# A change to a kernel

A Trainium2 kernel in raw Bass. Each change is traced through the code before it is run; then its result is given, and at the end why.

## The inputs

From the reference program:

~~~python
kernel_name = 'mk_sandwich_d1_jaxref_r2_9a5a61'
~~~

The reference program's inputs, by name, type and shape:

~~~text
L0_attn_x: float32 [2, 4096, 512]
L0_attn_w_qkv: float32 [1536, 512]
L0_attn_w_proj: float32 [512, 512]
L0_attn_b_proj: float32 [512]
L0_ffn_Wq: float32 [512, 512]
L0_ffn_Wk: float32 [512, 512]
L0_ffn_Wv: float32 [512, 512]
L0_ffn_Wqa: float32 [512, 64]
L0_ffn_Wqb: float32 [64, 512]
L0_ffn_Wka: float32 [512, 64]
L0_ffn_Wkb: float32 [64, 512]
L0_ffn_Wg1a: float32 [512, 16]
L0_ffn_Wg1b: float32 [16, 512]
L0_ffn_bg1: float32 [512]
L0_ffn_Wg2a: float32 [512, 16]
L0_ffn_Wg2b: float32 [16, 512]
L0_ffn_bg2: float32 [512]
L0_ffn_We: float32 [512, 4]
L0_ffn_Wga: float32 [512, 64]
L0_ffn_Wgb: float32 [64, 512]
L0_ffn_norm_w: float32 [64]
L0_ffn_Wo: float32 [512, 512]
~~~

## The kernel

This version passes the check below. Parts that the changes do not touch are left out, as marked.

~~~python
import concourse.bass as bass
from concourse import mybir
from contextlib import ExitStack
BATCH, SEQ, C = 2, 4096, 512
P = 128
KT = C // P
TILES = SEQ // P
GT = 4
GROUPS = TILES // GT
H1, D1 = 16, 32
H2, D2 = 8, 64
PAIRS = H2 // 2
NEXP = 4
REGION = 13316
PATHS = 1 + NEXP
LORA, GLR = 64, 16
ROW_G, ROW_ONE = LORA, LORA + 2 * GLR
HALF = P // 2
NORMALIZER = 16.0
EPS = 1e-5
EPS_Z = 1.1920928955078125e-07
W_SCALE = 64.0
QZ_SCALE = 64.0
TINY = 1e-30
LS_SCALE = 16.0
S_SCALE = 8.0
REGION2 = 13056
ACT_SET_LN_EXP = 6
CONSTS = {}
_at = 0
for _name, _n in (("ident", P), ("causal", P), ("centred", P), ("halves", 2), ("blocks", P),
                  ("score", NEXP), ("one_rows", 1),
                  ("take_low", 1), ("take_high", 1)):
    CONSTS[_name] = (_at, _at + _n)
    _at += _n
N_CONSTS = _at
L_COLS = 2 * P + NEXP
def sandwich_kernel(nc, x_d, wqkv_d, wproj_d, bproj_d, wb_d, wl_d, ws_d, wo_d, nw_d, consts_d, out_d):
    f32, f16 = mybir.dt.float32, mybir.dt.float16
    ALU = mybir.AluOpType
    ACT = mybir.ActivationFunctionType
    X = mybir.AxisListType.X
    q_d = nc.dram_tensor("q_cols", [BATCH * TILES, P, KT * P], f32, kind="Internal").ap()
# ... lines 44 to 48 left out
    with ExitStack() as ctx:
        def sb(name, *shape, dt=f32):
            return ctx.enter_context(nc.sbuf_tensor(name, [P, *shape], dt))
# ... lines 52 to 62 left out
        def const(name):
            a, b = CONSTS[name]
            return cst[:, a:b]
        ident, causal, centred, halves = const("ident"), const("causal"), const("centred"), const("halves")
        blocks, score, one_rows = const("blocks"), const("score"), const("one_rows")
# ... lines 68 to 73 left out
        cursor = [0, 0]
        def cut(*shape, own=0, dt=f32):
            n = 1
            for k in shape:
                n *= k
            words = n // 2 if dt == f16 else n
            a = (region, region2)[own][:, cursor[own]:cursor[own] + words]
            cursor[own] += words
            if dt == f16:
                a = a.bitcast(f16)
            if len(shape) == 1:
                return a
            names = "abcd"[:len(shape)]
            return a.rearrange(f"p ({' '.join(names)}) -> p {' '.join(names)}", **dict(zip(names, shape)))
# ... lines 88 to 91 left out
        k16 = cut(2, C, dt=f16)
        assert cursor[0] <= REGION, cursor
        cursor[0] = 0
        moment = cut(KT, C)
        ctxT = cut(KT, P)
        cursor[0] = 2 * GT * C
        w_in = cut(KT, 2 * C)
        cursor[0] = 2 * GT * C
        mix_f = cut(KT, C)
        cursor[0] = 0
        qz, xn = cut(C), cut(2, C, dt=f16)
        xnT, qz16 = cut(2, KT, P, dt=f16), cut(2, KT, P, dt=f16)
        logit_s, lowf = cut(4), cut(2, P)
        low = cut(4, P, dt=f16)
        gch = cut(3 * C)
        logsig = cut(3, C)
        ls16 = gch[:, 0:2 * C].bitcast(f16).rearrange("p (x a b) -> p x a b", x=2, a=2)
        v, vm = cut(2, C), cut(NEXP, C)
        ep1, em1, ep2, em2 = cut(C), cut(C), cut(C), cut(C)
        q1g, k1g, q2g, k2g = ep1, em1, ep2, em2
        kd = cut(C)
        q1T, k1T, q2T, k2T = cut(PAIRS, P), cut(PAIRS, P), cut(PAIRS, P), cut(PAIRS, P)
        assert cursor[0] <= REGION, cursor
        qm = cut(NEXP, PAIRS, P, own=1)
        am1, am2 = cut(2, PAIRS, P, own=1), cut(2, PAIRS, P, own=1)
        state = cut(PAIRS, PATHS, P, own=1)
        carry = cut(PAIRS, PATHS, D2, own=1)
# ... lines 119 to 155 left out
        psum = ctx.enter_context(nc.psum_tensor("psum", [P, 8, 512], f32))
        bank = [psum[:, i, :] for i in range(8)]
        bank16 = [x.bitcast(f16) for x in bank]
        sems = {}
        def S(name):
            if name not in sems:
                sems[name] = ctx.enter_context(nc.semaphore(name))
            return sems[name]
        CREDITS = {
# ... lines 165 to 179 left out
        def cur(n):
            return n + 2
        def prev(n):
            return n + 1
        def loads(n, p):
            return (n - p) * 8 + 16
        def wait_alone(eng, sem, value):
            eng.wait_ge(sem, value)
            eng.nop(nofuse=True)
        def whole(ap):
            return ap.rearrange("p a b -> p (a b)")
        def batches(eng):
            return eng.Fori(0, BATCH)
# ... lines 193 to 195 left out
            def load_tile(u, slot):
                sp.dma_start(x4[:, slot, :], x_t[bass.ds(u, 1), :, :].rearrange("a p c -> (a p) c")).then_inc(S(f"x4{slot}_in"), 16)
            def load(j, p):
                sp.dma_start(xb[:, p, :], x_p[bass.ds(j, 1), p, :, :].rearrange("a p c -> (a p) c")).then_inc(S(f"xb{p}_in"), 16)
                sp.dma_start(qb[:, p, :, :].rearrange("p a b -> p (a b)"),
                             q_p[bass.ds(j, 1), p, :, :].rearrange("a p c -> (a p) c")).then_inc(S(f"qb{p}_in"), 16)
            def store(j, p):
                wait_alone(sp, S("out_ok"), cur(j * 2 + p))
                sp.dma_start(out_p[bass.ds(j, 1), p, :, :].rearrange("a p c -> (a p) c"), ob[:, p, :]).then_inc(S(f"out{p}"), 16)
# ... lines 205 to 237 left out
        def _(pe):
# ... lines 239 to 242 left out
            def mm3(out, lhs, rhs, start, stop):
                mm(out, lhs(0), rhs(0), start=start, stop=False)
                mm(out, lhs(0), rhs(1), start=False, stop=False)
                return mm(out, lhs(1), rhs(0), start=False, stop=stop)
            def den(n, p, ahead=True):
                pe.wait_ge(S(f"qb{p}_in"), loads(n, p))
                if ahead:
                    pe.wait_ge(S("carry_ok"), n)
                for g in range(KT):
                    last = mm(bank[3][:, g * P:(g + 1) * P], kden[:, g, :], qb[:, p, g, :], start=True, stop=True)
                last.then_inc(S("den_pe"), 1)
            def y_mm(n):
                pe.wait_ge(S("qz_ok"), cur(n))
                mm(bank[3], ones16[0:HALF, :], bias16[0:HALF, :], start=True, stop=False)
                for g in range(KT):
                    last = mm3(bank[3], lambda x: qz16[:, x, g, :], lambda x: mix[:, x, g, :], False, g == KT - 1)
                last.then_inc(S("y_pe"), 1)
# ... lines 260 to 278 left out
            def label_bc(n):
                pe.wait_ge(S("labi_ok"), cur(n))
                pe.wait_ge(S("am1_ok"), prev(n))
                mm(bank[0][:, 0:P], ones16[:, :], lab_i[:, :], start=True, stop=True).then_inc(S("rx_pe"), 1)
            def second(out, which, k):
                if which == 1:
                    return mm(out, low[:, 1, :], ws[:, 0, k, :], start=True, stop=True)
                h = slice(0, LORA) if which < 3 else slice(LORA, P)
                mm(out, low[:, which, :], ws[:, 0, k, :], start=True, stop=False)
                return mm(out, low[h, which, :], ws[h, 1, k, :], start=False, stop=True)
            def gates(n):
                pe.wait_ge(S("low_ok"), cur(n))
                pe.wait_ge(S("low0_ok"), cur(n))
                pe.wait_ge(S("am1_ok"), prev(n))
                pe.wait_ge(S("am2_ok"), prev(n))
                for k, which in ((0, 1), (1, 1), (2, 0)):
                    last = second(bank[4 + k], which, k)
                last.then_inc(S("g_pe"), 1)
            def wide(n, where, w0, done):
                for g in range(KT):
                    last = mm3(bank[where], lambda x: xnT[:, x, g, :], lambda x: wb[:, x, g, w0:w0 + C], g == 0, g == KT - 1)
                last.then_inc(S(done), 1)
            def project_v(n):
                pe.wait_ge(S("carry1_ok"), prev(n))
                wide(n, 1, 2 * C, "v_pe")
            def project_k2(n):
                pe.wait_ge(S("v_ok"), cur(n))
                second(bank[1], 3, 4).then_inc(S("k2_pe"), 1)
            def project_k(n):
                pe.wait_ge(S("mb_ok"), cur(n))
                for g in range(KT):
                    mm3(bank[0], lambda x: xnT[:, x, g, :], lambda x: wb[:, x, g, C:2 * C], g == 0, g == KT - 1)
            def project_q(n):
                pe.wait_ge(S("ls_ok"), cur(n))
                second(bank[4], 2, 3)
                wide(n, 5, 0, "q1_pe")
            def cumulate(n):
                pe.wait_ge(S("lsl_ok"), cur(n))
                pe.wait_ge(S("same_ok"), cur(n))
                pe.wait_ge(S("hm_ok"), cur(n))
                pe.wait_ge(S("kd_ok"), cur(n))
                pe.wait_ge(S("carry_ok"), prev(n))
                for gate, weights, done in ((0, centred16[:, :], "cum1_pe"), (1, same_d[:, :], "cum_pe")):
                    mm(bank[1 + gate], weights, ls16[:, 0, gate, :], start=True, stop=False)
                    mm(bank[1 + gate], weights, ls16[:, 1, gate, :], start=False, stop=True).then_inc(S(done), 1)
            def half_sums(n):
                pe.wait_ge(S("e1_ok"), cur(n))
                for pr in range(PAIRS):
# ... lines 327 to 333 left out
            def transposes(n):
                pe.wait_ge(S("sil_ok"), cur(n))
                for src, where, ready in ((q1g, 5, "q1g_ok"), (k1g, 0, "k1g_ok"), (q2g, 4, "q2g_ok"), (k2g, 6, "k2g_ok")):
                    pe.wait_ge(S(ready), cur(n))
                    for g in range(PAIRS):
                        last = nc.tensor.transpose(bank[where][:, g * P:(g + 1) * P], src[:, g * P:(g + 1) * P], ident)
                    last.then_inc(S("tr_pe"), 1)
            def scores(n, path):
                kT, qT, where, k_ready, q_ready = ((k1T, q1T, (0, 5), "k1T_ok", "q1T_ok"), (k2T, q2T, (4, 6), "k2T_ok", "q2T_ok"))[path]
                pe.wait_ge(S(q_ready), cur(n))
                pe.wait_ge(S(k_ready), cur(n))
                for pr in range(PAIRS):
                    for odd in range(2):
                        h = slice(odd * D2, odd * D2 + D2)
                        last = mm(bank[where[odd]][:, pr * P:(pr + 1) * P], kT[h, pr, :], qT[h, pr, :], start=True, stop=True)
                last.then_inc(S("a_pe"), 1)
            def state_products(n, p, ahead):
                pe.wait_ge(S("vm_ok"), cur(n))
                pe.wait_ge(S("exs_ok"), cur(n))
                for pr in range(PAIRS):
                    mm(bank[1][:, pr * P:(pr + 1) * P], k1g[:, pr * P:(pr + 1) * P], v[:, p, pr * P:(pr + 1) * P], start=True, stop=True)
                pe.wait_ge(S("e2_ok"), cur(n))
                if ahead:
                    pe.wait_ge(S("x1_ok"), cur(n + 1))
                for pr in range(PAIRS):
                    for odd in range(2):
                        h = 2 * pr + odd
                        last = mm(psum[odd * D2:odd * D2 + D2, 2 + pr // 2, (pr % 2) * 256:(pr % 2) * 256 + 256],
                                  k2g[:, h * D2:(h + 1) * D2], vm[:, :, h * D2:(h + 1) * D2], start=True, stop=True)
                last.then_inc(S("u_pe"), 1)
            def inter(n):
                pe.wait_ge(S("out_ok"), prev(n))
                pe.wait_ge(S("state_ok"), cur(n))
                pe.wait_ge(S("qm_ok"), cur(n))
                for pr in range(PAIRS):
                    for path in range(PATHS):
                        q = q1T[:, pr, :] if path == 0 else qm[:, path - 1, pr, :]
                        last = mm(bank[7][:, pr * P:(pr + 1) * P], q, state[:, pr, path, :],
                                  start=(pr == 0 and path == 0), stop=False, skip_group_check=True)
                last.then_inc(S("inter_pe"), 1)
            def intra(n, p):
                pe.wait_ge(S("am_ok"), cur(n))
                for pr in range(PAIRS):
                    for odd in range(2):
                        h = 2 * pr + odd
                        last = mm(bank[7][:, h * D2:(h + 1) * D2], am1[:, odd, pr, :], v[:, p, h * D2:(h + 1) * D2],
                                  start=False, stop=True, skip_group_check=True)
                last.then_inc(S("o_pe"), 1)
            def og_transpose(n):
                pe.wait_ge(S("og_ok"), cur(n))
                for g in range(KT):
                    for part in range(2):
                        at = (part * KT + g) * P
                        last = nc.tensor.transpose(bank16[7][:, at:at + P], og16[:, part, g * P:(g + 1) * P], ident16[:, :])
                last.then_inc(S("og_pe"), 1)
            def out_mm(n):
                pe.wait_ge(S("ogT_ok"), cur(n))
                for g in range(KT):
                    last = mm3(bank[7], lambda x: ogT[:, x, g, :], lambda x: wo[:, x, g, :], g == 0, g == KT - 1)
                last.then_inc(S("wo_pe"), 1)
            def step(n, p, front=True, back=True, ahead=True):
                m, mp = n - 1, 1 - p
                if front:
                    low_rank(n)
                    project_v(n)
                    gates(n)
                    project_k2(n)
                    label_bc(n)
                if back:
                    inter(m)
                    intra(m, mp)
                if ahead:
                    den(n + 1, mp)
                if front:
                    project_k(n)
                    project_q(n)
                if back:
                    og_transpose(m)
                if front:
                    cumulate(n)
                if back:
                    out_mm(m)
                if front:
                    half_sums(n)
                if ahead:
                    y_mm(n + 1)
                if front:
                    transposes(n)
# ... lines 422 to 438 left out
                def keys(g, p, t):
                    u = g * GT + t
                    pe.wait_ge(S("xT4_full"), cur(u))
                    pe.wait_ge(S("kl_ok"), prev(u))
                    for k in range(KT):
                        last = mm3(bank[2], lambda x: xT4[:, p, x, k, t * P:(t + 1) * P], lambda x: wqk[:, x, k, C:2 * C],
                                   k == 0, k == KT - 1)
                    last.then_inc(S("k_pe"), 1)
                def queries(g, p, m):
                    if m == 0:
                        pe.wait_ge(S("xT4_full"), g * GT + GT + 1)
                    pe.wait_ge(S("q_read"), g * KT + m + 1)
                    for k in range(KT):
                        last = mm3(bank[3], lambda x: wqk[:, x, k, m * P:(m + 1) * P], lambda x: xT4[:, p, x, k, :],
                                   k == 0, k == KT - 1)
                    last.then_inc(S("q_pe"), 1)
                def moments(g, p, t, first, final):
                    pe.wait_ge(S("kl_ok"), cur(g * GT + t))
                    for j in range(KT):
                        for x, y_, begins, ends in ((0, 0, True, False), (0, 1, False, False), (1, 0, False, True)):
                            last = mm(bank[4 + j], xn8[:, p * GT + t, x * C + j * P:x * C + (j + 1) * P], k16[:, y_, :],
                                      start=first and begins, stop=final and ends, skip_group_check=True)
                    last.then_inc(S("moment_pe"), 1)
                def group(g, p, first=False, ahead=True):
                    for t in range(GT):
                        keys(g, p, t)
                        if ahead:
                            transpose4(g + 1, 1 - p, t)
                        queries(g, p, t)
                        moments(g, p, t, first and t == 0, not ahead and t == GT - 1)
# ... lines 469 to 505 left out
        def _(act):
# ... lines 507 to 511 left out
            for k in range(KT):
                act.wait_ge(S(f"wqk{k}_in"), 16)
                ac(wqk[:, 0, k, :], w_in[:, k, :], ACT.Copy, scale=W_SCALE).then_inc(S("wqk_high"), 1)
            act.wait_ge(S("setup"), 1)
            def rstd_of(n, k, src, eps):
                ac(junk[:, :], src, ACT.Square, accum_out=ss[:, k, :]).then_inc(S(f"ss{k}_ok"), 1)
                act.wait_ge(S(f"ss{k}_ok"), n + 1)
                ac(lnv[:, k, :], ss[:, k, :], ACT.Ln, bias=eps[:, :], scale=1.0 / C).then_inc(S(f"lnv{k}_ok"), 1)
                act.wait_ge(S(f"lnv{k}_ok"), n + 1)
                ac(rstd[:, k, :], lnv[:, k, :], ACT.Exp, scale=-0.5).then_inc(S(f"rstd{k}"), 1)
            def to_cols(n, dst, where, k, done):
                act.wait_ge(S("tr_pe"), n * 4 + 2 + k)
                ac(dst.rearrange("p a b -> p (a b)"), bank[where], ACT.Copy).then_inc(S(done), 1)
            def ahead_centre(n, p):
                act.wait_ge(S(f"xb{p}_in"), loads(n, p))
                ac(junk[:, :], xb[:, p, :], ACT.Copy, scale=1.0 / C, accum_out=xmean[:, :]).then_inc(S("xmean_ok"), 1)
                act.wait_ge(S("xmean_ok"), n + 1)
                ac(xb[:, p, :], xb[:, p, :], ACT.Identity, bias=xmean[:, :], scale=-1.0).then_inc(S("xc_ok"), 1)
            def ahead_norm1(n):
                act.wait_ge(S("y_pe"), cur(n))
                rstd_of(n, 0, bank[3], eps_y)
            def ahead_norm2(n, p):
                act.wait_ge(S("x1_ok"), cur(n))
                rstd_of(n, 1, x1[:, p, :], zero_eps)
                act.wait_ge(S("rstd1"), n + 1)
                act.wait_ge(S("t_pe"), prev(n))
                ac(xn[:, 0], x1[:, p, :], ACT.Copy, scale=rstd[:, 1, :]).then_inc(S("xnh_ok"), 1)
            def ahead_full(n, p):
                act.wait_ge(S("t_pe"), cur(n))
                act.wait_ge(S("q1_pe"), prev(n))
                ac(xnT.rearrange("p x a b -> p (x a b)"), bank16[7], ACT.Copy).then_inc(S("xnT_ok"), 1)
                ac(x1[:, p, :], x1[:, p, :], ACT.Identity, bias=xmean[:, :]).then_inc(S("x1m_ok"), 1)
            def ahead_z(n):
                act.wait_ge(S("den_pe"), cur(n))
                ac(bank[3], bank[3], ACT.Ln, bias=eps_z[:, :]).then_inc(S("zln_ok"), 1)
                act.wait_ge(S("zln_ok"), n + 1)
                ac(bank[3], bank[3], ACT.Exp, scale=-1.0).then_inc(S("z_ok"), 1)
            def front_low(n):
                act.wait_ge(S("low_pe"), cur(n))
                act.wait_ge(S("low_ok"), prev(n))
                ac(lowf[:, 0, :], bank[7][:, 0:P], ACT.Identity, bias=one_rows, scale=1.0 / (W_SCALE * S_SCALE))
                ac(lowf[:, 1, :], bank[7][:, P:2 * P], ACT.Copy, scale=1.0 / (W_SCALE * S_SCALE)).then_inc(S("low1_ok"), 1)
                ac(logit_s, bank[7][:, 2 * P:2 * P + NEXP], ACT.Copy, scale=1.0 / W_SCALE).then_inc(S("low0_ok"), 1)
            def front_router(n):
                act.wait_ge(S("ldiff_ok"), n + 1)
                ac(lexp[:, :], ldiff[:, :], ACT.Exp, accum_out=lsum[:, :]).then_inc(S("lexp_ok"), 1)
            def front_gates(n, part):
                if part == 1:
                    act.wait_ge(S("abs_ok"), cur(n))
                    ac(gch, gch, ACT.Exp, scale=-1.0).then_inc(S("ex_ok"), 1)
                    act.wait_ge(S("ex_ok"), cur(n))
                    ac(gch, gch, ACT.Ln, bias=1.0).then_inc(S("ln_ok"), 1)
                    return
                act.wait_ge(S("g_pe"), cur(n))
                act.wait_ge(S("ls_ok"), prev(n))
                ac(gch, psum[:, 4:7, :].rearrange("p a b -> p (a b)"), ACT.Abs).then_inc(S("abs_ok"), 1)
            def front_sig_high(n):
                act.wait_ge(S("ls_ok"), cur(n))
                ac(ls16[:, 0].rearrange("p a b -> p (a b)"), logsig[:, 0:2, :].rearrange("p a b -> p (a b)"), ACT.Copy,
                   scale=LS_SCALE).then_inc(S("lsh_ok"), 1)
            def front_sig(n):
                ac(logsig[:, 2, :], logsig[:, 2, :], ACT.Exp).then_inc(S("sig_ok"), 1)
            def front_v(n, p):
                act.wait_ge(S("v_pe"), cur(n))
                ac(v[:, p, :], bank[1], ACT.Copy, scale=1.0 / W_SCALE).then_inc(S("v_ok"), 1)
            def front_ke(n):
                act.wait_ge(S("kd_ok"), cur(n))
                ac(kd, kd, ACT.Exp).then_inc(S("ke_ok"), 1)
            def front_exps(n):
                act.wait_ge(S("cum1_pe"), cur(n))
                act.wait_ge(S("tr_pe"), n * 4 + 1)
                act.wait_ge(S("u_pe"), prev(n))
                ac(ep1, bank[1], ACT.Exp, scale=1.0 / LS_SCALE)
                ac(em1, bank[1], ACT.Exp, scale=-1.0 / LS_SCALE).then_inc(S("e1_ok"), 1)
                act.wait_ge(S("cum_pe"), cur(n))
                ac(ep2, bank[2], ACT.Exp, scale=1.0 / LS_SCALE)
                ac(em2, bank[2], ACT.Exp, scale=-1.0 / LS_SCALE).then_inc(S("e2_ok"), 1)
            def front_exs(n, p):
                act.wait_ge(S("sum_pe"), cur(n))
                act.wait_ge(S("state_ok"), prev(n))
                ac(exs[:, p, :, :, :].rearrange("p a b c -> p (a b c)"), bank[1][:, 0:PAIRS * 10], ACT.Exp,
                   scale=1.0 / LS_SCALE).then_inc(S("exs_ok"), 1)
            def front_transposed(n):
                act.wait_ge(S("inter_pe"), prev(n))
                act.wait_ge(S("a_pe"), n * 2 + 1)
                to_cols(n, q1T, 5, 0, "q1T_ok")
                to_cols(n, k1T, 0, 1, "k1T_ok")
            def front_transposed2(n):
                act.wait_ge(S("qm_ok"), prev(n))
                to_cols(n, q2T, 4, 2, "q2T_ok")
                to_cols(n, k2T, 6, 3, "k2T_ok")
            def back_square(n):
                act.wait_ge(S("o_pe"), cur(n))
                act.wait_ge(S("og_ok"), prev(n))
                ac(osq[:, :], bank[7], ACT.Square).then_inc(S("osq_ok"), 1)
            def back_rms(n):
                act.wait_ge(S("oms_ok"), n + 2)
                ac(oln[:, :], oms[:, :], ACT.Ln, bias=zero_eps[:, :], scale=1.0 / D2).then_inc(S("oln_ok"), 1)
                act.wait_ge(S("oln_ok"), n + 1)
                ac(ors[:, :], oln[:, :], ACT.Exp, scale=-0.5).then_inc(S("ors_ok"), 1)
            def back_og(n):
                act.wait_ge(S("og_pe"), cur(n))
                act.wait_ge(S("wo_pe"), prev(n))
                ac(ogT[:, :, :, :].rearrange("p x a b -> p (x a b)"), bank16[7], ACT.Copy).then_inc(S("ogT_ok"), 1)
            def back_norm3(n):
                act.wait_ge(S("wo_pe"), cur(n))
                rstd_of(n, 2, bank[7], eps_scaled)
            def step(n, p, front=True, back=True, ahead=True):
                m = n - 1
                if front:
                    front_low(n)
                    front_v(n, p)
                    front_gates(n, 0)
                    front_router(n)
                    front_gates(n, 1)
                    front_ke(n)
                if ahead:
                    ahead_z(n + 1)
                if back:
                    back_square(m)
                if front:
                    front_sig_high(n)
                if back:
                    back_rms(m)
                if front:
                    front_sig(n)
                if back:
                    back_og(m)
                if front:
                    front_exps(n)
                if back:
                    back_norm3(m)
                if front:
                    front_exs(n, p)
                if ahead:
                    ahead_centre(n + 1, 1 - p)
                    ahead_norm1(n + 1)
                if front:
                    front_transposed(n)
# ... lines 651 to 656 left out
            with batches(act) as b:
                def norm_tile(u):
                    act.wait_ge(S("xmv_ok"), u + 1)
                    ac(lnv1[:, :], mv1[:, 1:2], ACT.Ln, bias=zero_eps[:, :]).then_inc(S("xlnv_ok"), 1)
                    act.wait_ge(S("xlnv_ok"), u + 1)
                    ac(rstd1[:, :], lnv1[:, :], ACT.Exp, scale=-0.5).then_inc(S("xrstd_ok"), 1)
                def full4(g, p, t):
                    act.wait_ge(S("xT4_pe"), cur(g * GT + t))
                    ac(xT4[:, p, :, :, t * P:(t + 1) * P].rearrange("p x k c -> p (x k) c"),
                       bank16[t % 2].rearrange("p (k c) -> p k c", k=2 * KT), ACT.Copy).then_inc(S("xT4_full"), 1)
                def key_high(u):
                    act.wait_ge(S("k_pe"), cur(u))
                    act.wait_ge(S("moment_pe"), prev(u))
                    act.wait_ge(S("kacc_ok"), prev(u))
                    ac(k16[:, 0, :], bank[2], ACT.Relu).then_inc(S("kh_ok"), 1)
                def query(g, m):
                    if m == 0:
                        act.wait_ge(S("q4_out"), g * (16 * GT) + 1)
                    act.wait_ge(S("q_pe"), g * KT + m + 2)
                    ac(q4[:, :, m, :], bank[3].rearrange("p (t c) -> p t c", t=GT), ACT.Relu,
                       scale=1.0 / W_SCALE).then_inc(S("q_read"), 1)
                def high(u, slot, moments_before=None):
                    act.wait_ge(S("xf_ok"), cur(u))
                    if moments_before is not None:
                        act.wait_ge(S("moment_pe"), prev(moments_before))
                    ac(xn8[:, slot, 0:C], xf, ACT.Copy).then_inc(S("xh_ok"), 1)
                def store_q(g):
                    wait_alone(act, S("q_read"), g * KT + KT + 1)
                    for t in range(GT):
                        act.dma_start(q_g[bass.ds(g, 1), t, :, :].rearrange("a p c -> (a p) c"),
                                      q4[:, t, :, :].rearrange("p a b -> p (a b)")).then_inc(S("q4_out"), 16)
# ... lines 688 to 748 left out
            def then_step(instruction):
                instruction.then_inc(S("late_steps"), 1)
                prepared[0] += 1
                pool.wait_ge(S("late_steps"), prepared[0])
            def late(src, dst, scale, by, lo, hi):
                flat_to = dst.rearrange("p x a b -> p x (a b)")
                then_step(nc.gpsimd.tensor_scalar(src[:, lo:hi], src[:, lo:hi], by, scale, ALU.mult, ALU.mult))
                then_step(nc.gpsimd.tensor_scalar(flat_to[:, 0, lo:hi], src[:, lo:hi], 1.0, 1.0, ALU.mult, ALU.mult))
                then_step(nc.gpsimd.tensor_tensor(flat_to[:, 1, lo:hi], src[:, lo:hi], flat_to[:, 0, lo:hi], ALU.subtract))
            def row_sums(w, rows):
                half = C // 2
                tree = fold[:, 0:rows, :]
                then_step(nc.gpsimd.tensor_tensor(tree, w[:, :, 0:half], w[:, :, half:C], ALU.add))
                while half > 1:
                    half //= 2
                    then_step(nc.gpsimd.tensor_tensor(tree[:, :, 0:half], tree[:, :, 0:half], tree[:, :, half:2 * half], ALU.add))
                then_step(nc.gpsimd.tensor_scalar(wsum[:, 0:rows], tree[:, :, 0], 1.0 / C, 1.0, ALU.mult, ALU.mult))
            def centre_rows(w, rows):
                for g in range(rows):
                    then_step(nc.gpsimd.tensor_scalar(w[:, g, :], w[:, g, :], wsum[:, g:g + 1], 1.0, ALU.subtract, ALU.mult))
            def late_bias():
                row_sums(bproj[:, :].unsqueeze(1), 1)
                then_step(nc.gpsimd.tensor_scalar(bproj[:, :], bproj[:, :], wsum[:, 0:1], 2 * W_SCALE, ALU.subtract, ALU.mult))
                then_step(nc.gpsimd.tensor_scalar(bias16[:, :], bproj[:, :], 1.0, 1.0, ALU.mult, ALU.mult))
                low = slice(HALF // 2, HALF)
                then_step(nc.gpsimd.tensor_tensor(bias16[low, :], bproj[low, :], bias16[low, :], ALU.subtract))
# ... lines 775 to 791 left out
            def late_gates():
                gate_rows = ws_in[:, 0:2 * C]
                nc.gpsimd.tensor_scalar(gate_rows, whole(ws[:, 1, 0:2, :]), const("take_low"), 1.0, ALU.mult, ALU.mult)
                then_step(nc.gpsimd.tensor_scalar(whole(ws[:, 0, 0:2, :]), whole(ws[:, 0, 0:2, :]), const("take_high"), 1.0,
                                                  ALU.mult, ALU.mult))
                nc.gpsimd.tensor_tensor(whole(ws[:, 0, 0:2, :]), whole(ws[:, 0, 0:2, :]), gate_rows, ALU.add).then_inc(S("late_split"), 1)
                pool.wait_ge(S("late_split"), 1)
            def centre_projection(b, n):
                if n == 0:
                    wait_alone(pool, S("wproj_in"), b * 16 + 16)
                    row_sums(wproj, KT)
                else:
                    centre_rows(wproj, KT)
                    pool.sem_inc(S("wproj_ok"), 1)
            def load_context_weights():
                pool.dma_start(wv, wqkv_d[:, :, 2 * C:3 * C]).then_inc(S("wv_in"), 16)
                pool.dma_start(wproj, wproj_d).then_inc(S("wproj_in"), 16)
            def add_keys(u):
                pool.wait_ge(S("kl_ok"), cur(u))
                pool.wait_ge(S("kacc_ok"), prev(u))
                nc.gpsimd.tensor_tensor(kacc, kacc, k16, ALU.add).then_inc(S("kacc_ok"), 1)
            def back_qm(n):
                pool.wait_ge(S("q2T_ok"), cur(n))
                pool.wait_ge(S("mb_ok"), cur(n))
                pool.wait_ge(S("state_ok"), cur(n))
                pool.wait_ge(S("inter_pe"), prev(n))
                for e in range(NEXP):
                    last = nc.gpsimd.tensor_tensor(qm[:, e, :, :], q2T, mb[:, e, :].unsqueeze(1).to_broadcast([P, PAIRS, P]), ALU.mult)
                last.then_inc(S("qm_ok"), 1)
            def back_am(n):
                pool.wait_ge(S("am2_ok"), cur(n))
                pool.wait_ge(S("am1_ok"), cur(n))
                nc.gpsimd.tensor_tensor(am1[:, :, :, :], am1[:, :, :, :], am2[:, :, :, :], ALU.add).then_inc(S("am_ok"), 1)
            def front_vm(n, p):
                pool.wait_ge(S("v_ok"), cur(n))
                pool.wait_ge(S("hm_ok"), cur(n))
                wait_alone(pool, S("u_pe"), prev(n))
                for e in range(NEXP):
                    last = nc.gpsimd.tensor_scalar(vm[:, e, :], v[:, p, :], m4[:, e:e + 1], 1.0, ALU.mult, ALU.mult)
                last.then_inc(S("vm_ok"), 1)
            def front_k2(n):
                pool.wait_ge(S("kfac_ok"), n + 1)
                nc.gpsimd.tensor_tensor(kd.rearrange("p (h d) -> p h d", h=H2), kd.rearrange("p (h d) -> p h d", h=H2),
                                        kfac[:, :].unsqueeze(2).to_broadcast([P, H2, D2]), ALU.mult).then_inc(S("kr_ok"), 1)
                pool.wait_ge(S("e2_ok"), cur(n))
                pool.wait_ge(S("kr_ok"), cur(n))
                nc.gpsimd.tensor_tensor(k2g, kd, em2, ALU.mult).then_inc(S("k2g_ok"), 1)
# ... lines 839 to 850 left out
            def step(n, p, front=True, back=True):
                if back:
                    back_qm(n - 1)
                    back_am(n - 1)
                if front:
                    front_vm(n, p)
                    front_k2(n)
                    front_state(n)
# ... lines 859 to 883 left out
        def _(dve):
# ... lines 885 to 903 left out
            def flat(ap):
                return ap.rearrange("p a b -> p (a b)")
            def heads(ap):
                return ap.rearrange("p (h d) -> p h d", h=H2)
            def wide(ap, n):
                return ap.unsqueeze(2).to_broadcast([ap.shape[0], ap.shape[1], n])
            def split(n, dst, src, high, done):
                ve.tensor_copy(dst[:, 0], src).then_inc(S(high), 1)
                dve.wait_ge(S(high), n + 1)
                ve.tensor_tensor(dst[:, 1], src, dst[:, 0], ALU.subtract).then_inc(S(done), 1)
            def ahead_residual(n, p, again=True):
                if again:
                    dve.wait_ge(S("out_ok"), n)
                dve.wait_ge(S("rstd0"), n + 1)
                dve.wait_ge(S("xc_ok"), cur(n))
                ve.scalar_tensor_tensor(x1[:, p, :], bank[3], rstd[:, 0, :], xb[:, p, :], ALU.mult, ALU.subtract).then_inc(S("x1_ok"), 1)
            def ahead_low(n, p):
                dve.wait_ge(S("xnh_ok"), cur(n))
                ve.scalar_tensor_tensor(xn[:, 1], x1[:, p, :], rstd[:, 1, :], xn[:, 0], ALU.mult, ALU.subtract).then_inc(S("xn_ok"), 1)
            def back_masks(n):
                dve.wait_ge(S("a_pe"), n * 2 + 2)
                dve.wait_ge(S("o_pe"), prev(n))
                for odd in range(2):
                    last = ve.tensor_tensor(am1[:, odd, :, :], bank[(0, 5)[odd]].rearrange("p (a b) -> p a b", a=PAIRS),
                                            causal.unsqueeze(1).to_broadcast([P, PAIRS, P]), ALU.mult)
                last.then_inc(S("am1_ok"), 1)
            def back_masks2(n):
                dve.wait_ge(S("a_pe"), n * 2 + 3)
                dve.wait_ge(S("am_ok"), prev(n))
                for odd in range(2):
                    last = ve.tensor_tensor(am2[:, odd, :, :], bank[(4, 6)[odd]].rearrange("p (a b) -> p a b", a=PAIRS),
                                            same_c[:, :].unsqueeze(1).to_broadcast([P, PAIRS, P]), ALU.mult)
                last.then_inc(S("am2_ok"), 1)
            def back_carry1(n):
                dve.wait_ge(S("u_pe"), cur(n))
                dve.wait_ge(S("state_ok"), cur(n))
                for odd in range(2):
                    h = slice(odd * D2, odd * D2 + D2)
                    last = ve.tensor_tensor(carry[h, :, 0, :], bank[1][h, :].rearrange("p (a b) -> p a b", a=PAIRS)[:, :, h],
                                            state[h, :, 0, h], ALU.add)
                last.then_inc(S("carry1_ok"), 1)
            def back_carry(n):
                for odd in range(2):
                    h = slice(odd * D2, odd * D2 + D2)
                    last = ve.tensor_tensor(carry[h, :, 1:PATHS, :], psum[h, 2:4, :].rearrange("p a (r e d) -> p (a r) e d", r=2, e=NEXP),
                                            state[h, :, 1:PATHS, h], ALU.add)
                last.then_inc(S("carry_ok"), 1)
            def front_low(n):
                dve.wait_ge(S("low1_ok"), cur(n))
                dve.wait_ge(S("q1_pe"), prev(n))
                up, down = slice(0, LORA), slice(LORA, P)
                g, g_low, g_copy = slice(ROW_G, ROW_ONE), slice(0, 2 * GLR), slice(2 * GLR, 4 * GLR)
                ve.tensor_copy(low[up, 0:4:2, :], lowf[up, :, :])
                ve.tensor_copy(low[down, 1:4:2, :], lowf[down, :, :])
                ve.tensor_copy(low[g_copy, 1, :], lowf[g, 0, :]).then_inc(S("lowh_ok"), 1)
                dve.wait_ge(S("lowh_ok"), n + 1)
                ve.tensor_tensor(low[g_low, 1, :], lowf[g, 0, :], low[g, 1, :], ALU.subtract)
                ve.tensor_tensor(low[down, 0:4:2, :], lowf[up, :, :], low[up, 0:4:2, :], ALU.subtract)
                ve.tensor_tensor(low[up, 3, :], lowf[down, 1, :], low[down, 3, :], ALU.subtract).then_inc(S("low_ok"), 1)
            def front_router(n):
                dve.wait_ge(S("low0_ok"), cur(n))
                ve.reduce_max(lmax[:, :], logit_s, X).then_inc(S("lmax_ok"), 1)
                dve.wait_ge(S("lmax_ok"), n + 1)
                ve.tensor_scalar(ldiff[:, :], logit_s, lmax[:, :], None, ALU.subtract).then_inc(S("ldiff_ok"), 1)
                dve.wait_ge(S("ldiff_ok"), n + 1)
                ve.scalar_tensor_tensor(lscore[:, :], ldiff[:, :], 0.0, score, ALU.is_equal, ALU.mult).then_inc(S("lscore_ok"), 1)
                dve.wait_ge(S("lscore_ok"), n + 1)
                ve.reduce_max(lab[:, :], lscore[:, :], X).then_inc(S("lab_ok"), 1)
                dve.wait_ge(S("lab_ok"), n + 1)
                dve.wait_ge(S("rx_pe"), prev(n))
                ve.tensor_scalar(lab_i[:, :], ident, lab[:, :], None, ALU.mult).then_inc(S("labi_ok"), 1)
                dve.wait_ge(S("vm_ok"), prev(n))
                ve.tensor_scalar(m4[:, :], score, lab[:, :], None, ALU.is_equal).then_inc(S("m4_ok"), 1)
                dve.wait_ge(S("m4_ok"), n + 1)
                dve.wait_ge(S("sum_pe"), prev(n))
                ve.tensor_tensor(hm[:, :, :], wide(m4[:, :], 2), halves.unsqueeze(1).to_broadcast([P, NEXP, 2]), ALU.mult).then_inc(S("hm_ok"), 1)
            def front_prob(n):
                dve.wait_ge(S("lexp_ok"), cur(n))
                ve.reciprocal(rr[:, :], lsum[:, :]).then_inc(S("rr_ok"), 1)
                dve.wait_ge(S("rr_ok"), n + 1)
                ve.tensor_scalar(rq[:, :], rr[:, :], D2 ** -0.5, None, ALU.mult).then_inc(S("rq_ok"), 1)
            def front_masks(n):
                dve.wait_ge(S("rx_pe"), cur(n))
# ... lines 987 to 994 left out
            def front_logsig(n):
                dve.wait_ge(S("ln_ok"), cur(n))
                dve.wait_ge(S("sum_pe"), prev(n))
                dve.wait_ge(S("sil_ok"), prev(n))
                ve.scalar_tensor_tensor(flat(logsig), psum[:, 4:7, :].rearrange("p a b -> p (a b)"), 0.0, gch,
                                        ALU.min, ALU.subtract).then_inc(S("ls_ok"), 1)
            def front_sil(n, p):
                dve.wait_ge(S("sig_ok"), cur(n))
                ve.tensor_tensor(sil[:, p, :], bank[6], logsig[:, 2, :], ALU.mult).then_inc(S("sil_ok"), 1)
            def front_lslow(n):
                dve.wait_ge(S("lsh_ok"), n + 1)
                ve.scalar_tensor_tensor(flat(ls16[:, 1]), flat(logsig[:, 0:2, :]), LS_SCALE, flat(ls16[:, 0]),
                                        ALU.mult, ALU.subtract).then_inc(S("lsl_ok"), 1)
            def front_kmax(n):
                dve.wait_ge(S("k2_pe"), cur(n))
                ve.reduce_max(kmax[:, :], heads(bank[1]), X).then_inc(S("kmax_ok"), 1)
            def front_kdiff(n):
                dve.wait_ge(S("kmax_ok"), n + 1)
                dve.wait_ge(S("kr_ok"), prev(n))
                dve.wait_ge(S("k2g_ok"), prev(n))
                ve.tensor_tensor(heads(kd), heads(bank[1]), wide(kmax[:, :], D2), ALU.subtract).then_inc(S("kd_ok"), 1)
            def front_kfac(n):
                dve.wait_ge(S("ke_ok"), cur(n))
                ve.reduce_sum(ksum[:, :], heads(kd), X).then_inc(S("ksum_ok"), 1)
                dve.wait_ge(S("ksum_ok"), n + 1)
                ve.reciprocal(krec[:, :], ksum[:, :]).then_inc(S("krec_ok"), 1)
                dve.wait_ge(S("krec_ok"), n + 1)
                ve.tensor_scalar(kfac[:, :], krec[:, :], rr[:, :], None, ALU.mult).then_inc(S("kfac_ok"), 1)
            def front_gated_1(n):
                dve.wait_ge(S("e1_ok"), cur(n))
                dve.wait_ge(S("q1_pe"), cur(n))
                ve.scalar_tensor_tensor(q1g, bank[5], D2 ** -0.5 / W_SCALE, ep1, ALU.mult, ALU.mult).then_inc(S("q1g_ok"), 1)
                ve.scalar_tensor_tensor(k1g, bank[0], 1.0 / W_SCALE, em1, ALU.mult, ALU.mult).then_inc(S("k1g_ok"), 1)
            def front_gated_q2(n):
                dve.wait_ge(S("e2_ok"), cur(n))
                dve.wait_ge(S("rq_ok"), n + 1)
                ve.scalar_tensor_tensor(q2g, bank[4], rq[:, :], ep2, ALU.mult, ALU.mult).then_inc(S("q2g_ok"), 1)
            def front_decay(n, p):
                dve.wait_ge(S("exs_ok"), cur(n))
                dve.wait_ge(S("state_ok"), prev(n))
                ve.tensor_tensor(decay[:, :, :], exs[:, 1 - p, :, :, 1], exs[:, p, :, :, 0], ALU.mult).then_inc(S("decay_ok"), 1)
            def ahead_qz(n, p):
                dve.wait_ge(S("z_ok"), cur(n))
                for g in range(KT):
                    last = ve.scalar_tensor_tensor(qz[:, g * P:(g + 1) * P], qb[:, p, g, :], ksum_q[:, g:g + 1],
                                                   bank[3][:, g * P:(g + 1) * P], ALU.mult, ALU.mult)
                last.then_inc(S("qzf_ok"), 1)
            def ahead_qz_split(n):
                dve.wait_ge(S("qzf_ok"), n + 1)
                dve.wait_ge(S("y_pe"), prev(n))
                split(n, qz16.rearrange("p x a b -> p x (a b)"), qz[:, :], "qzh_ok", "qz_ok")
            def back_norm(n):
                dve.wait_ge(S("osq_ok"), cur(n))
                ve.reduce_sum(oms[:, :], heads(osq[:, :]), X).then_inc(S("oms_ok"), 1)
            def back_normed(n, p):
                dve.wait_ge(S("ors_ok"), n + 1)
                ve.tensor_tensor(heads(og[:, :]), heads(bank[7]), wide(ors[:, :], D2), ALU.mult).then_inc(S("on_ok"), 1)
            def back_gated(n, p):
                dve.wait_ge(S("on_ok"), cur(n))
                ve.tensor_tensor(og[:, :], og[:, :], sil[:, p, :], ALU.mult).then_inc(S("ogf_ok"), 1)
            def back_split(n):
                dve.wait_ge(S("ogf_ok"), n + 1)
                dve.wait_ge(S("og_pe"), prev(n))
                split(n, og16[:, :, :], og[:, :], "ogh_ok", "og_ok")
            def back_out(n, p):
                dve.wait_ge(S(f"out{p}"), (n - p) * 8 + 1)
                dve.wait_ge(S("rstd2"), n + 1)
                dve.wait_ge(S("x1m_ok"), cur(n))
                ve.scalar_tensor_tensor(ob[:, p, :], bank[7], rstd[:, 2, :], x1[:, p, :], ALU.mult, ALU.add).then_inc(S("out_ok"), 1)
            def step(n, p, front=True, back=True, ahead=True):
                m, mp = n - 1, 1 - p
                if back:
                    back_masks(m)
                    back_carry1(m)
                    back_masks2(m)
                if front:
                    front_low(n)
                    front_router(n)
                if back:
                    back_carry(m)
                if front:
                    front_masks(n)
                    front_kmax(n)
                    front_kdiff(n)
                    front_prob(n)
                    front_logsig(n)
                if ahead:
                    ahead_qz(n + 1, mp)
                if back:
                    back_norm(m)
                if front:
                    front_lslow(n)
                if back:
                    back_normed(m, mp)
                    back_gated(m, mp)
                    back_split(m)
                if front:
                    front_kfac(n)
                    front_sil(n, p)
                if ahead:
                    ahead_qz_split(n + 1)
                if front:
                    front_gated_1(n)
                    front_gated_q2(n)
                if back:
                    back_out(m, mp)
                if front:
                    front_decay(n, p)
                if ahead:
                    ahead_residual(n + 1, mp)
                    ahead_low(n + 1, mp)
            with batches(dve) as b:
                dve.wait_ge(S("out_ok"), b * TILES + 1)
                def tile_stats(g, t):
                    u = g * GT + t
                    dve.wait_ge(S(f"x4{t}_in"), g * 16 + 16)
                    ve.bn_stats(st1[:, :], x4[:, t, :]).then_inc(S("xst_ok"), 1)
                    wait_alone(dve, S("xst_ok"), u + 1)
                    ve.bn_aggr(mv1[:, :], st1[:, :]).then_inc(S("xmv_ok"), 1)
                def tile_normed(g, p, t):
                    u = g * GT + t
                    dve.wait_ge(S("xrstd_ok"), u + 1)
                    ve.tensor_scalar(xf, x4[:, t, :], mv1[:, 0:1], rstd1[:, :], ALU.subtract, ALU.mult).then_inc(S("xf_ok"), 1)
                    dve.wait_ge(S("xf_ok"), cur(u))
                    dve.wait_ge(S("xh_ok"), cur(u))
                    ve.tensor_tensor(xn8[:, p * GT + t, C:2 * C], xf, xn8[:, p * GT + t, 0:C], ALU.subtract).then_inc(S("xn8_ok"), 1)
                def key_low(u):
                    dve.wait_ge(S("kh_ok"), cur(u))
                    ve.scalar_tensor_tensor(k16[:, 1, :], bank[2], 0.0, k16[:, 0, :], ALU.max, ALU.subtract).then_inc(S("kl_ok"), 1)
                def group(g, p, ahead=True, more=True):
                    for t in range(GT):
                        now = g * GT + t
# ... lines 1127 to 1180 left out
def layouts(i):
    import numpy as np
    def tiles(w):
        return np.ascontiguousarray(w.reshape(w.shape[0] // P, P, w.shape[1]).transpose(1, 0, 2))
    a = {k: np.asarray(v) for k, v in i.items()}
    low = np.zeros((C, L_COLS), np.float32)
# ... lines 1187 to 1193 left out
    for gate, (w, bias) in enumerate((("L0_ffn_Wg1b", "L0_ffn_bg1"), ("L0_ffn_Wg2b", "L0_ffn_bg2"))):
# ... lines 1195 to 1201 left out
    def put(name, value):
        lo, hi = CONSTS[name]
        cst[:value.shape[0], lo:hi] = value
# ... lines 1205 to 1214 left out
    return {
# ... lines 1216 to 1223 left out
        "nw": np.ascontiguousarray(np.tile(a["L0_ffn_norm_w"], 2)[:, None]),
        "consts": cst,
    }
def kernel(**inputs):
# ... lines 1228 to 1232 left out
    args = [nc.dram_tensor(f"{n}_in", a.shape, mybir.dt.from_np(a.dtype), kind="ExternalInput").ap() for n, a in arrays.items()]
    out = nc.dram_tensor("out_rows", (BATCH * SEQ, C), mybir.dt.float32, kind="ExternalOutput").ap()
# ... lines 1235 to 1238 left out
~~~

## The check

Each version is built for the chip and then run in the instruction-level simulator with its race detector on. The run must end, and the outputs must be finite and agree with the reference within bounds. A version can fail by a data race, a semaphore race, a deadlock, NaN or inf, wrong values, a read of memory that it has not written, or a refusal by the build. The simulator fills memory that was never written with NaN and refuses most reads of bytes that still belong to an earlier tile.

## Change 1, to the kernel above

~~~diff
--- before.py
+++ after.py
@@ -11,7 +11,7 @@
 H2, D2 = 8, 64
 PAIRS = H2 // 2
 NEXP = 4
-REGION = 13316
+REGION = 13060
 PATHS = 1 + NEXP
 LORA, GLR = 64, 16
 ROW_G, ROW_ONE = LORA, LORA + 2 * GLR
@@ -24,6 +24,7 @@
 TINY = 1e-30
 LS_SCALE = 16.0
 S_SCALE = 8.0
+LOW_SCALE = 1.0 / (W_SCALE * S_SCALE)
 REGION2 = 13056
 ACT_SET_LN_EXP = 6
 CONSTS = {}
@@ -101,7 +102,7 @@
         cursor[0] = 0
         qz, xn = cut(C), cut(2, C, dt=f16)
         xnT, qz16 = cut(2, KT, P, dt=f16), cut(2, KT, P, dt=f16)
-        logit_s, lowf = cut(4), cut(2, P)
+        logit_s = cut(4)
         low = cut(4, P, dt=f16)
         gch = cut(3 * C)
         logsig = cut(3, C)
@@ -308,9 +309,10 @@
                 pe.wait_ge(S("mb_ok"), cur(n))
                 for g in range(KT):
                     mm3(bank[0], lambda x: xnT[:, x, g, :], lambda x: wb[:, x, g, C:2 * C], g == 0, g == KT - 1)
-            def project_q(n):
+            def project_q2(n):
                 pe.wait_ge(S("ls_ok"), cur(n))
                 second(bank[4], 2, 3)
+            def project_q1(n):
                 wide(n, 5, 0, "q1_pe")
             def cumulate(n):
                 pe.wait_ge(S("lsl_ok"), cur(n))
@@ -351,7 +353,10 @@
                 pe.wait_ge(S("vm_ok"), cur(n))
                 pe.wait_ge(S("exs_ok"), cur(n))
                 for pr in range(PAIRS):
-                    mm(bank[1][:, pr * P:(pr + 1) * P], k1g[:, pr * P:(pr + 1) * P], v[:, p, pr * P:(pr + 1) * P], start=True, stop=True)
+                    for odd in range(2):
+                        h = 2 * pr + odd
+                        mm(psum[odd * D2:odd * D2 + D2, 1, pr * D2:(pr + 1) * D2],
+                           k1g[:, h * D2:(h + 1) * D2], v[:, p, h * D2:(h + 1) * D2], start=True, stop=True)
                 pe.wait_ge(S("e2_ok"), cur(n))
                 if ahead:
                     pe.wait_ge(S("x1_ok"), cur(n + 1))
@@ -402,11 +407,13 @@
                 if back:
                     inter(m)
                     intra(m, mp)
+                if front:
+                    project_k(n)
+                    project_q2(n)
                 if ahead:
                     den(n + 1, mp)
                 if front:
-                    project_k(n)
-                    project_q(n)
+                    project_q1(n)
                 if back:
                     og_transpose(m)
                 if front:
@@ -548,10 +555,13 @@
                 ac(bank[3], bank[3], ACT.Exp, scale=-1.0).then_inc(S("z_ok"), 1)
             def front_low(n):
                 act.wait_ge(S("low_pe"), cur(n))
-                act.wait_ge(S("low_ok"), prev(n))
-                ac(lowf[:, 0, :], bank[7][:, 0:P], ACT.Identity, bias=one_rows, scale=1.0 / (W_SCALE * S_SCALE))
-                ac(lowf[:, 1, :], bank[7][:, P:2 * P], ACT.Copy, scale=1.0 / (W_SCALE * S_SCALE)).then_inc(S("low1_ok"), 1)
+                act.wait_ge(S("q1_pe"), prev(n))
+                up, down = slice(0, LORA), slice(LORA, P)
+                parts = bank[7][:, 0:2 * P].rearrange("p (x c) -> p x c", x=2)
                 ac(logit_s, bank[7][:, 2 * P:2 * P + NEXP], ACT.Copy, scale=1.0 / W_SCALE).then_inc(S("low0_ok"), 1)
+                ac(low[up, 0:4:2, :], parts[up], ACT.Copy, scale=LOW_SCALE)
+                ac(low[down, 1, :], parts[down, 0, :], ACT.Identity, bias=one_rows[down, :], scale=LOW_SCALE)
+                ac(low[down, 3, :], parts[down, 1, :], ACT.Copy, scale=LOW_SCALE).then_inc(S("low1_ok"), 1)
             def front_router(n):
                 act.wait_ge(S("ldiff_ok"), n + 1)
                 ac(lexp[:, :], ldiff[:, :], ACT.Exp, accum_out=lsum[:, :]).then_inc(S("lexp_ok"), 1)
@@ -625,8 +635,6 @@
                     front_router(n)
                     front_gates(n, 1)
                     front_ke(n)
-                if ahead:
-                    ahead_z(n + 1)
                 if back:
                     back_square(m)
                 if front:
@@ -635,6 +643,8 @@
                     back_rms(m)
                 if front:
                     front_sig(n)
+                if ahead:
+                    ahead_z(n + 1)
                 if back:
                     back_og(m)
                 if front:
@@ -939,7 +949,7 @@
                 dve.wait_ge(S("state_ok"), cur(n))
                 for odd in range(2):
                     h = slice(odd * D2, odd * D2 + D2)
-                    last = ve.tensor_tensor(carry[h, :, 0, :], bank[1][h, :].rearrange("p (a b) -> p a b", a=PAIRS)[:, :, h],
+                    last = ve.tensor_tensor(carry[h, :, 0, :], bank[1][h, 0:PAIRS * D2].rearrange("p (a b) -> p a b", a=PAIRS),
                                             state[h, :, 0, h], ALU.add)
                 last.then_inc(S("carry1_ok"), 1)
             def back_carry(n):
@@ -950,16 +960,14 @@
                 last.then_inc(S("carry_ok"), 1)
             def front_low(n):
                 dve.wait_ge(S("low1_ok"), cur(n))
-                dve.wait_ge(S("q1_pe"), prev(n))
                 up, down = slice(0, LORA), slice(LORA, P)
                 g, g_low, g_copy = slice(ROW_G, ROW_ONE), slice(0, 2 * GLR), slice(2 * GLR, 4 * GLR)
-                ve.tensor_copy(low[up, 0:4:2, :], lowf[up, :, :])
-                ve.tensor_copy(low[down, 1:4:2, :], lowf[down, :, :])
-                ve.tensor_copy(low[g_copy, 1, :], lowf[g, 0, :]).then_inc(S("lowh_ok"), 1)
-                dve.wait_ge(S("lowh_ok"), n + 1)
-                ve.tensor_tensor(low[g_low, 1, :], lowf[g, 0, :], low[g, 1, :], ALU.subtract)
-                ve.tensor_tensor(low[down, 0:4:2, :], lowf[up, :, :], low[up, 0:4:2, :], ALU.subtract)
-                ve.tensor_tensor(low[up, 3, :], lowf[down, 1, :], low[down, 3, :], ALU.subtract).then_inc(S("low_ok"), 1)
+                parts = bank[7][:, 0:2 * P].rearrange("p (x c) -> p x c", x=2)
+                minus = (ALU.mult, ALU.subtract)
+                ve.scalar_tensor_tensor(low[down, 0:4:2, :], parts[up], LOW_SCALE, low[up, 0:4:2, :], *minus)
+                ve.scalar_tensor_tensor(low[g_low, 1, :], parts[g, 0, :], LOW_SCALE, low[g, 1, :], *minus)
+                ve.tensor_scalar(low[g_copy, 1, :], parts[g, 0, :], LOW_SCALE, None, ALU.mult)
+                ve.scalar_tensor_tensor(low[up, 3, :], parts[down, 1, :], LOW_SCALE, low[down, 3, :], *minus).then_inc(S("low_ok"), 1)
             def front_router(n):
                 dve.wait_ge(S("low0_ok"), cur(n))
                 ve.reduce_max(lmax[:, :], logit_s, X).then_inc(S("lmax_ok"), 1)
@@ -967,6 +975,7 @@
                 ve.tensor_scalar(ldiff[:, :], logit_s, lmax[:, :], None, ALU.subtract).then_inc(S("ldiff_ok"), 1)
                 dve.wait_ge(S("ldiff_ok"), n + 1)
                 ve.scalar_tensor_tensor(lscore[:, :], ldiff[:, :], 0.0, score, ALU.is_equal, ALU.mult).then_inc(S("lscore_ok"), 1)
+            def front_label(n):
                 dve.wait_ge(S("lscore_ok"), n + 1)
                 ve.reduce_max(lab[:, :], lscore[:, :], X).then_inc(S("lab_ok"), 1)
                 dve.wait_ge(S("lab_ok"), n + 1)
@@ -1068,8 +1077,9 @@
                     back_carry1(m)
                     back_masks2(m)
                 if front:
+                    front_router(n)
                     front_low(n)
-                    front_router(n)
+                    front_label(n)
                 if back:
                     back_carry(m)
                 if front:
@@ -1078,8 +1088,6 @@
                     front_kdiff(n)
                     front_prob(n)
                     front_logsig(n)
-                if ahead:
-                    ahead_qz(n + 1, mp)
                 if back:
                     back_norm(m)
                 if front:
@@ -1092,6 +1100,7 @@
                     front_kfac(n)
                     front_sil(n, p)
                 if ahead:
+                    ahead_qz(n + 1, mp)
                     ahead_qz_split(n + 1)
                 if front:
                     front_gated_1(n)
~~~

### Trace

1. Hunks in order.
- `REGION` 13316 to 13060; `LOW_SCALE` = 1/512 added.
- `lowf` (256 words) dropped from the cut.
- `project_q` split into `project_q2` (bank 4, `ls_ok`) and `project_q1` (bank 5, `q1_pe`).
- `state_products`: the bank 1 products become per head, partitions `odd*64`, columns `pr*64`.
- PE `step`: `den(n+1)` (bank 3) moves behind `project_k` and `project_q2`.
- ACT `front_low`: writes `low` directly from bank 7, waits `q1_pe` instead of `low_ok`, `logit_s` first.
- ACT `ahead_z` moves behind `front_sig`.
- `back_carry1` reads bank 1 columns 0:256.
- DVE `front_low` reads bank 7; `q1_pe` and `lowh_ok` waits go.
- `front_label` split from `front_router`; DVE order router, low, label.
- DVE `ahead_qz` moves next to `ahead_qz_split`.

2. Does the main-phase cut fit? In words: qz, xn, xnT, qz16 2048; `logit_s` 4; `low` 256; `gch`, `logsig` 3072; `v`, `vm` 3072; four exps 2048; `kd` 512; four transposed tiles 2048. Sum 13060 words = 52240 bytes, equal to the new `REGION`; the assert holds with zero slack. `w_in` ends at 4096 + 4096 = 8192.

3. Does the first-phase cut fit? The first `assert cursor[0] <= REGION` covers lines 88 to 91, which are left out. From their uses: `q4` 2048, `xT4` 4096, `xn8` 4096, `k16` 512 words, 10752 together, 2308 under the limit. If `xf` (512 words) is cut there too, the sum is 11264, under the new constant as well as the old one. The cuts themselves are not printed, so this stays open as a possible build refusal.

4. Are all of `low`'s bytes written, with the old values? ACT writes rows 0:64 of parts 0 and 2, rows 64:128 of parts 1 and 3. DVE writes rows 64:128 of parts 0 and 2 (residual of the up rows), rows 0:32 and 32:64 of part 1, rows 0:64 of part 3. That covers 128 rows by 4 parts. The scale is a power of two, so `parts * LOW_SCALE` equals the old `lowf` apart from the bias. The bias `one_rows` is kept only for `low[down, 1, :]`; the new DVE lines on rows 64:96 and the up rows omit it. `ROW_ONE` = 96 lies outside those rows; the contents come from `layouts`, left out.

5. Same-engine hazards in DVE `front_low`: reads are `low[up, 0:4:2]`, `low[g, 1]`, `low[down, 3]`, all ACT-written and covered by `dve.wait_ge(S("low1_ok"), cur(n))`, incremented on ACT's last write. DVE's four writes are disjoint from these reads and from each other, so dropping `lowh_ok` loses nothing.

6. Legality: each `scalar_tensor_tensor` has one PSUM tensor input, one SBUF input and an immediate scalar. The Trainium skill, "PSUM — Partial Sum Buffer", allows VectorE one tensor input from PSUM. With a single SBUF input no two SBUF start partitions can differ. All starts are 0, 32 or 64; the f16 outputs go to SBUF.

7. Bank 7: can ACT, DVE and PE meet? ACT's four reads end with `low1_ok`; DVE starts after it. `low0_ok` now fires early but only releases reads of SBUF `logit_s`. The next printed PE write is `inter(m)`, behind `gates(n)`, which has `pe.wait_ge(S("low_ok"), cur(n))`; for n = 1 that is 3, raised by the last DVE read. ACT's next bank 7 read, `back_square`, waits `o_pe`. Ordered throughout.

8. Overwriting `low` at tile n: PE readers of tile n-1 are `gates`, `project_k2`, `project_q2`. ACT waits `q1_pe >= prev(n)`: 1 at n = 0 (the value DVE waited for before), 2 at n = 1, 32 at n = 31. `project_q1(n-1)` still follows `project_q2(n-1)`, and the Trainium skill, "TensorE: Matmul & The Clock Gate", states matmuls start and end in program order. DVE's reads of tile n-1 precede `low_ok`, which `gates(n-1)` waited for before `q1_pe`. DVE's own writes inherit the order through `low1_ok`. `logit_s` is protected by ACT's `ldiff_ok` wait in the previous step.

9. Bank 1 products. For pr = 0, odd = 0: `k1g[:, 0:64]` against `v[:, p, 0:64]` into partitions 0:64, columns 0:64. For pr = 3, odd = 1: h = 7, columns 448:512 of both operands, partitions 64:128, columns 192:256. These are the diagonal blocks the old `[:, :, h]` picked. `back_carry1` reads `bank[1][h, 0:256]` as [64, 4, 64], matching `carry[h, :, 0, :]`. Each matmul has `start=True, stop=True`; clearing bits leaves earlier columns' data in place. The two halves are column tiles on disjoint quadrants. Waits `exs_ok` and `u_pe` are unchanged.

10. What did `den` order for `project_k` and `project_q2`? Its waits are `qb*_in` and `carry_ok`. `back_carry(m)` precedes `front_masks(n)` on DVE, and `project_k` waits `mb_ok`, so nothing for bank 0 is lost; `front_masks` is partly left out. Bank 4 keeps `ls_ok`; bank 5 inherits it, since `project_q1` is issued after that wait. `den` keeps `carry_ok` for bank 3.

11. Waits that moved with `ahead_z` and `ahead_qz`. ACT lost `den_pe` ahead of `back_square` (own `o_pe`), `front_sig_high` (`ls_ok`), `back_rms` (`oms_ok`), `front_sig` (behind `ls_ok`). DVE lost `z_ok` ahead of `back_norm` (`osq_ok`), `front_lslow` (`lsh_ok`), `back_normed` (`ors_ok`), `back_gated` (`on_ok`), `back_split` (`ogf_ok`), `front_kfac` (`ke_ok`), `front_sil` (`sig_ok`). Each carries its own producer wait or, like `front_sig`, stands behind it. `y_mm` still waits `qz_ok` before rewriting bank 3; `qzf_ok` separates the now adjacent write and read of `qz`. The reload wait for `qb` is left out.

12. A cycle? `den(n+1)` now needs `mb_ok` and `ls_ok`; DVE reaches `front_logsig` needing only `ln_ok`, which ACT gives before `ahead_z`. ACT reaches `ahead_z` needing `o_pe`, `ls_ok`, `oms_ok`, all produced before `den` or before `ahead_qz`. PE's `og_transpose` needs `og_ok` from `back_split`, ahead of `ahead_qz`, which needs only `ors_ok`. DVE `front_router` needs `low0_ok`, ACT's first instruction; ACT `front_router` needs `ldiff_ok`, now earlier. `y_mm` needs `qz_ok`, which depends on `z_ok` and `sig_ok` alone. The graph stays acyclic, and every increment count per tile is as before, apart from the dropped `lowh_ok`.

13. Weighing. The printed lines show no certain fault. The riskiest new access is DVE reading bank 7 between ACT's reads and `inter`, closed by `low1_ok` and by `pe.wait_ge(S("low_ok"), cur(n))` in `gates`. The open risk is the first-phase assert of step 3; it rests on unprinted lines. The forecast is a pass, with a build refusal as the main alternative.

Verdict before the run: it passes the check (chance of passing: 64 in 100).

### Result

The version passed the check. It also gave the right result on a Trainium2 chip.

## Why change 1 passed

A near version failed with a data race:

~~~text
PsumBankConflict: PSUM bank conflict (core 0): DVE READ(psum) and the earlier Activation READ(psum) both use PSUM bank 7, partitions 0-31, and nothing orders them: the earlier instruction is Activation instruction #251 and engine DVE is only synchronized with Activation instructions through #250.
Prior Instruction I-2932 : ACT Activation out=[dt.float32@region_set+2048:[[13060, 128], [1, 4]]] in=[dt.float32@psum_set+3840:[[4096, 128], [1, 4]], 0, 0.015625, 0] func=ActivationFunctionType.Copy  update:S[low0_ok]++1
[cut]
~~~

From that version to this one:

~~~diff
--- before.py
+++ after.py
@@ -559,8 +559,8 @@
                 up, down = slice(0, LORA), slice(LORA, P)
                 parts = bank[7][:, 0:2 * P].rearrange("p (x c) -> p x c", x=2)
+                ac(logit_s, bank[7][:, 2 * P:2 * P + NEXP], ACT.Copy, scale=1.0 / W_SCALE).then_inc(S("low0_ok"), 1)
                 ac(low[up, 0:4:2, :], parts[up], ACT.Copy, scale=LOW_SCALE)
                 ac(low[down, 1, :], parts[down, 0, :], ACT.Identity, bias=one_rows[down, :], scale=LOW_SCALE)
                 ac(low[down, 3, :], parts[down, 1, :], ACT.Copy, scale=LOW_SCALE).then_inc(S("low1_ok"), 1)
-                ac(logit_s, bank[7][:, 2 * P:2 * P + NEXP], ACT.Copy, scale=1.0 / W_SCALE).then_inc(S("low0_ok"), 1)
             def front_router(n):
                 act.wait_ge(S("ldiff_ok"), n + 1)
@@ -976,4 +976,5 @@
                 dve.wait_ge(S("ldiff_ok"), n + 1)
                 ve.scalar_tensor_tensor(lscore[:, :], ldiff[:, :], 0.0, score, ALU.is_equal, ALU.mult).then_inc(S("lscore_ok"), 1)
+            def front_label(n):
                 dve.wait_ge(S("lscore_ok"), n + 1)
                 ve.reduce_max(lab[:, :], lscore[:, :], X).then_inc(S("lab_ok"), 1)
@@ -1077,6 +1078,7 @@
                     back_masks2(m)
                 if front:
+                    front_router(n)
                     front_low(n)
-                    front_router(n)
+                    front_label(n)
                 if back:
                     back_carry(m)
~~~

The change gives PSUM bank 7 a new reader: DVE's `front_low` now reads `parts` there, where the kernel above read the SBUF copy `lowf` and only ACT read the bank at that point of the step. The rule comes from the Trainium skill, "PSUM — Partial Sum Buffer": two engines on one bank and quadrant at once collide, reads against reads and disjoint columns included. So every read of bank 7 in ACT's `front_low` must lie at or before the instruction that raises `low1_ok`, the only semaphore DVE's `front_low` waits for, unless an earlier wait on DVE's queue covers it.

This version puts `ac(logit_s, bank[7][:, 2 * P:2 * P + NEXP], ...)` first and `.then_inc(S("low1_ok"), 1)` on the fourth and last read. In the near version the `logit_s` copy stood after that increment, as in the kernel above, where it was harmless because DVE's `front_low` did not read the bank. The message names it: I-2932, with `update:S[low0_ok]++1`, is Activation #251, while DVE was synchronized only through #250, likely the `low1_ok` copy. The DVE instruction is cut from the message; it is likely the first read of `parts`, since `front_low` ran before `front_router` and its `low0_ok` wait.

The second DVE hunk adds another guard: `front_router(n)` waits `low0_ok` ahead of `front_low(n)`. Either edit alone: not run.

The trace in hindsight. The forecast was right. Step 7 decided it: ACT's four reads of bank 7 end with `low1_ok`, and DVE starts after it. Step 12 is false in "depends on `z_ok` and `sig_ok` alone": `ahead_qz_split` also waits `y_pe` at `prev(n)`, and `front_kfac`, earlier on DVE's queue, waits `ke_ok`; both are raised earlier, so no cycle follows. Step 12 also undercounts in "needing only `ln_ok`" and "needs only `ors_ok`": `front_logsig` waits `sum_pe` and `sil_ok` too and stands behind waits on `rx_pe`, `k2_pe` and `lexp_ok`, and `back_split` waits `og_pe` and stands behind waits on `osq_ok` and `lsh_ok`; none of these needs `den(n + 1)`. Step 7 is false in saying that `low0_ok` only releases reads of `logit_s`: PE's `gates` waits for it as well, and its early increment is harmless there because `gates` also waits `low_ok`. The sum 13060 of step 2 recounts. The pass settles step 3: the first-phase cut fits in 13060. It also settles the omitted bias of step 4 for these inputs. Steps 3, 4, 10 and 11 rested on left-out lines.

To carry over. When a second engine is made to read a PSUM bank directly instead of an SBUF copy, list every access of the first engine to that bank, other columns and plain reads included. Check that each of them ahead of the new read that shares a quadrant with it lies at or before the compute instruction or drain that raises the semaphore the new reader waits for, unless an earlier wait or barrier on the reader's queue, or a chain of waits through a third engine, covers it.
